# A change to a kernel

A Trainium2 kernel in raw Bass for eight cores. Each change is traced through the code before it is run; then its result is given, and at the end why.

## The inputs

From the reference program:

~~~python
kernel_name = 'mk_prb_d1_jaxref_1024_563fd7'
~~~

The reference program's inputs, by name, type and shape, before any split over the cores:

~~~text
L0_attn_x: float32 [8, 8192, 1024]
L0_attn_Wp: float32 [1024, 3072]
L0_attn_bp: float32 [3072]
L0_attn_Wu: float32 [1024, 1024]
L0_attn_bu: float32 [1024]
L0_attn_Wo: float32 [1024, 1024]
L0_attn_bo: float32 [1024]
L0_ffn_slot_init: float32 [64, 1024]
L0_ffn_w1: float32 [2048, 512]
L0_ffn_b1: float32 [512]
L0_ffn_w2: float32 [512, 64]
L0_ffn_b2: float32 [64]
L0_ffn_tau: float32 [1]
L0_ffn_Wih: float32 [3072, 1024]
L0_ffn_Whh: float32 [3072, 1024]
L0_ffn_bih: float32 [3072]
L0_ffn_bhh: float32 [3072]
L0_ffn_wq: float32 [1024, 256]
L0_ffn_bq: float32 [256]
L0_ffn_wk: float32 [1024, 256]
L0_ffn_bk: float32 [256]
L0_ffn_wv: float32 [1024, 1024]
L0_ffn_bv: float32 [1024]
L0_ffn_ln_g: float32 [1024]
L0_ffn_ln_b: float32 [1024]
L0_ffn_wvp: float32 [1024, 1024]
L0_ffn_bvp: float32 [1024]
L0_ffn_wo: float32 [1024, 1024]
L0_ffn_bo: float32 [1024]
~~~

## The kernel

This version passes the check below. Parts that the changes do not touch are left out, as marked.

~~~python
import numpy as np
import ml_dtypes
from contextlib import ExitStack
import concourse.bass as bass
import concourse.mybir as mybir
from concourse.bass_utils import run_bass_kernel_spmd
from concourse.hw_specs import get_activation_tables
def _act_set_idx(nc, funcs):
    for idx, fs in enumerate(get_activation_tables(nc.m.arch).values()):
        if all(f in fs for f in funcs):
            return idx
    raise ValueError(f"no activation table set contains {funcs}")
def _load_tab(eng, idx):
    return eng.add_instruction(mybir.InstLoadActFuncSet(
        name=eng.bass.get_next_instruction_name(),
        act_func_set_id=idx, ins=[], outs=[]))
F32 = mybir.dt.float32
BF16 = mybir.dt.bfloat16
AF = mybir.ActivationFunctionType
ALU = mybir.AluOpType
AX = mybir.AxisListType
T = 8192
TP = 512
NPH = T // TP
TPT = TP // 128
ND = 8
EPS = 1e-5
DQS = float(256 ** -0.5)
ORDER = [NPH - 2, NPH - 1] + list(range(NPH - 2))
NSPILL = NPH - 2
ROUTE = [max(10 + 6 * p, 8 * (p - 2) + 2) for p in range(NPH)]
NORM = {1: 3}
NORM.update((q, max(11 + 6 * (q - 2), 8 * (q - 3) + 4)) for q in range(2, NPH))
GH = (5, 7, 9)
NXB = 5
NYB = 5
BIAS_SEL = [((0, 6), 64), ((1, 7), 64), ((2, 8), 64), ((3, 9), 64),
            ((10,), 64), ((11,), 64),
            ((4,), 64), ((5,), 64),
            ((12,), 64), ((13,), 64),
            ((14, 16), 128), ((15, 17), 128)]
BIAS_ROWS = 18
CPACK = 64 + 128 + 57 + 64
BIAS_OFF = [sum(w for _, w in BIAS_SEL[:i]) for i in range(len(BIAS_SEL) + 1)]
SEMS = (
    ["ld_const", "ld_rows", "ld_w1t", "ld_w1s", "ld_w2", "ld_s0", "ld_bias"]
    + [f"ld_wp{j}" for j in range(ND)]
    + ["ld_x0", "ld_x1", "ld_xf0", "ld_xf1", "ld_xf2", "st_ys0", "st_ys1"]
    + [f"ld_cw{i}" for i in range(2)] + ["ld_xw0", "ld_xw1", "ld_tw", "ld_fw", "ld_wqk", "ld_wv",
                                         "ld_wvp", "ld_wo2", "ld_Wo"]
    + [f"ld_xo{i}" for i in range(NXB)] + [f"ld_ys{i}" for i in range(NYB)]
    + [f"st_o{i}" for i in range(NXB)]
    + ["pe_s0T", "pe_bh", "pe_xT", "pe_h", "pe_l", "pe_slot", "pe_aT", "pe_w", "pe_k", "pe_u",
       "pe_gh", "pe_den", "pe_siT", "pe_gi", "pe_snT", "pe_qk", "pe_sc", "pe_atT", "pe_v",
       "pe_c", "pe_st", "pe_yT", "pe_svT", "pe_svw", "pe_o"]
    + ["ve_pre", "ve_s0f", "ve_smf", "ve_biash", "ve_mom", "ve_xnf", "ve_l", "ve_max8",
       "ve_alpha", "ve_b", "ve_ys", "ve_gh", "ve_den", "ve_si", "ve_sif", "ve_rz", "ve_nin",
       "ve_snew", "ve_snf", "ve_scmax", "ve_attn", "ve_atT", "ve_y", "ve_yvar", "ve_y0",
       "ve_ylnf", "ve_svT", "ve_add"]
    + ["se_tau", "se_ln", "se_rs", "se_exps", "se_hf", "se_aT", "se_g", "se_s",
       "se_rz", "se_n", "se_qk", "se_scexp", "se_v", "se_yst", "se_yrst", "se_svw"]
)
def turns(p):
    return 64 * ((p - 2) // 3 + 1)
def w_bank(g):
    return g % 4
def sync_program(sy, t, sem):
    def load_x(p):
        for h in range(2):
            if p >= 1:
                sy.wait_ge(sem["se_ln"], 4 * (p - 1) + 2 * h + 2)
            sy.dma_start(out=t.x_sl[:, h, :, :],
                         in_=t.i_x[p * TP + h * 256:p * TP + (h + 1) * 256, :]
                         .rearrange("(n p) d -> p n d", p=128)).then_inc(sem[f"ld_x{h}"], 16)
    def transpose_xn(p):
        sy.wait_ge(sem["se_ln"], 4 * p + 4)
        if p >= 3:
            sy.wait_ge(sem["pe_u"], (p - 2) * ND)
            sy.wait_ge(sem["pe_h"], (p - 2) * 4)
        for i in range(TPT):
            sy.dma_start_transpose(out=t.xn_f[:, p % 3, :, i * 128:(i + 1) * 128],
                                   in_=t.xn_tm[:, p % 3, i, :]).then_inc(sem[f"ld_xf{p % 3}"], 16)
    load_x(0)
    sy.dma_start(out=t.cpack, in_=t.i_cpack).then_inc(sem["ld_const"], 16)
    sy.wait_ge(sem["ld_wp1"], 16)
    load_x(1)
    sy.dma_start(out=t.bias_s, in_=t.i_sel).then_inc(sem["ld_rows"], 16)
    sy.dma_start(out=t.s0_h[0:64, :], in_=t.i_slot[:, 0:512]).then_inc(sem["ld_rows"], 16)
    sy.dma_start(out=t.s0_h[64:128, :], in_=t.i_slot[:, 512:1024]).then_inc(sem["ld_rows"], 16)
    load_x(2)
    for J in range(NPH * ND):
        ph, j = divmod(J, ND)
        for q in range(2, NPH):
            if NORM[q] + 3 == J:
                transpose_xn(q)
                if q + 1 < NPH:
                    load_x(q + 1)
        if j == ND - 1 and ph < NSPILL:
            sy.wait_ge(sem["ve_ys"], ph * ND + ND)
            sy.dma_start(out=t.d_ys[ph], in_=t.ys[:, ph % 2, :, :]).then_inc(
                sem[f"st_ys{ph % 2}"], 16)
    def load_xo(n):
        q = ORDER[n]
        for h in range(2):
            sy.dma_start(out=t.xo[n % NXB][:, 2 * h:2 * h + 2, :],
                         in_=t.i_x[q * TP + h * 256:q * TP + (h + 1) * 256, :]
                         .rearrange("(n p) d -> p n d", p=128)).then_inc(
                sem[f"ld_xo{n % NXB}"], 16)
    def load_ys(n):
        sy.dma_start(out=t.yo[n % NYB], in_=t.d_ys[ORDER[n]]).then_inc(sem[f"ld_ys{n % NYB}"], 16)
    sy.wait_ge(sem["st_ys0"], 16 * (NSPILL // 2))
    sy.wait_ge(sem["st_ys1"], 16 * (NSPILL // 2))
    sy.wait_ge(sem["pe_v"], 1)
    load_xo(0)
    load_ys(4)
    sy.wait_ge(sem["pe_u"], NPH * ND)
    load_xo(1)
    sy.wait_ge(sem["pe_svT"], 1)
    load_ys(2)
    load_xo(2)
    load_ys(3)
    load_xo(3)
    sy.wait_ge(sem["pe_svw"], 1)
    load_xo(4)
    for n in range(5, NPH):
        sy.wait_ge(sem["pe_o"], (n - NYB) * TPT + TPT)
        load_ys(n)
        sy.wait_ge(sem[f"st_o{n % NXB}"], 64 * (n // NXB))
        load_xo(n)
    for i in range(NXB):
        sy.wait_ge(sem[f"st_o{i}"], 64 * len(range(i, NPH, NXB)))
def gpsimd_program(gp, t, sem):
    gp.dma_start(out=t.s0_bf[0:64, :], in_=t.i_slot[:, 0:512]).then_inc(sem["ld_s0"], 16)
    gp.dma_start(out=t.s0_bf[64:128, :], in_=t.i_slot[:, 512:1024]).then_inc(sem["ld_s0"], 16)
    gp.wait_ge(sem["ld_x0"], 16)
    for j in range(ND):
        if j >= 2:
            gp.wait_ge(sem[f"ld_wp{j - 2}"], 16)
        gp.dma_start(out=t.wp[:, j], in_=t.i_wp_pk[:, j * 3072:(j + 1) * 3072]).then_inc(
            sem[f"ld_wp{j}"], 16)
    gp.wait_ge(sem["ld_wp6"], 16)
    gp.dma_start(out=t.cw[:, 0], in_=t.i_w1s_pk.rearrange("p (k f) -> p k f", k=ND)).then_inc(
        sem["ld_w1s"], 16)
    gp.dma_start(out=t.w1t, in_=t.i_w1t_pk.rearrange("p (k f) -> p k f", k=ND)).then_inc(
        sem["ld_w1t"], 16)
    gp.dma_start(out=t.w2, in_=t.i_w2_pk.rearrange("p (k f) -> p k f", k=4)).then_inc(
        sem["ld_w2"], 16)
    gp.dma_start(out=t.bias_t[0:6, :], in_=t.i_bih.rearrange("(a b) -> a b", a=6)).then_inc(
        sem["ld_bias"], 16)
    gp.dma_start(out=t.bias_t[6:12, :], in_=t.i_bhh.rearrange("(a b) -> a b", a=6)).then_inc(
        sem["ld_bias"], 16)
    gp.dma_start(out=t.bias_t[12:14, :], in_=t.i_bv.rearrange("(a b) -> a b", a=2)).then_inc(
        sem["ld_bias"], 16)
    gp.dma_start(out=t.bias_t[14:16, :], in_=t.i_bo.rearrange("(a b) -> a b", a=2)).then_inc(
        sem["ld_bias"], 16)
    gp.dma_start(out=t.bias_t[16:18, :], in_=t.i_bof.rearrange("(a b) -> a b", a=2)).then_inc(
        sem["ld_bias"], 16)
    def jt(ap, i):
        return ap.rearrange("p (jt k f) -> p jt k f", jt=6, k=ND)[:, i]
    def pair(ap, i):
        for f in range(2):
            gp.dma_start(out=t.cw[:, f], in_=jt(ap, 2 * i + f)).then_inc(sem[f"ld_cw{f}"], 16)
    gp.wait_ge(sem["pe_bh"], 1)
    gp.wait_ge(sem["ld_xf0"], turns(3))
    pair(t.i_Whh_pk, 0)
    gp.wait_ge(sem["pe_gh"], 1)
    gp.wait_ge(sem["ld_xf1"], turns(7))
    pair(t.i_Whh_pk, 1)
    gp.wait_ge(sem["pe_gh"], 2)
    gp.wait_ge(sem["ld_xf0"], turns(9))
    pair(t.i_Whh_pk, 2)
    gp.wait_ge(sem["pe_gh"], 3)
    gp.wait_ge(sem["ld_xf1"], turns(10))
    pair(t.i_Wih_pk, 0)
    gp.wait_ge(sem["pe_slot"], 14)
    gp.wait_ge(sem["ld_xf2"], turns(14))
    gp.dma_start(out=t.tw, in_=jt(t.i_Wih_pk, 4)).then_inc(sem["ld_tw"], 16)
    gp.wait_ge(sem["se_ln"], NPH * 4)
    gp.wait_ge(sem["ld_xf0"], turns(15))
    for i in range(2):
        gp.dma_start(out=t.xw[:, i], in_=jt(t.i_Wih_pk, 2 + i)).then_inc(sem[f"ld_xw{i}"], 16)
    gp.wait_ge(sem["pe_h"], NPH * 4)
    gp.dma_start(out=t.wqk[:, :, 0:256], in_=t.i_wq_pk.rearrange("p (k f) -> p k f", k=ND)
                 ).then_inc(sem["ld_wqk"], 16)
    gp.dma_start(out=t.wqk[:, :, 256:512], in_=t.i_wk_pk.rearrange("p (k f) -> p k f", k=ND)
                 ).then_inc(sem["ld_wqk"], 16)
    gp.wait_ge(sem["pe_u"], 14 * ND)
    gp.dma_start(out=t.xn_f[:, 1], in_=jt(t.i_Wih_pk, 5)).then_inc(sem["ld_fw"], 16)
    wv = t.i_wv_pk.rearrange("p (k f c) -> p k f c", k=ND, f=2)
    gp.wait_ge(sem["pe_slot"], 15)
    gp.dma_start(out=t.wv[0], in_=wv[:, :, 0]).then_inc(sem["ld_wv"], 16)
    gp.wait_ge(sem["pe_slot"], NPH)
    gp.dma_start(out=t.wv[1], in_=wv[:, :, 1]).then_inc(sem["ld_wv"], 16)
    gp.wait_ge(sem["pe_gi"], 3)
    gp.dma_start(out=t.wvp, in_=t.i_wvp_pk.rearrange("p (k f) -> p k f", k=ND)).then_inc(
        sem["ld_wvp"], 16)
    gp.dma_start(out=t.wo2, in_=t.i_wo2_pk.rearrange("p (k f) -> p k f", k=ND)).then_inc(
        sem["ld_wo2"], 16)
    gp.wait_ge(sem["pe_u"], 15 * ND)
    gp.dma_start(out=t.Wo, in_=t.i_Wo_pk.rearrange("p (k f) -> p k f", k=ND)).then_inc(
        sem["ld_Wo"], 16)
def tensor_program(pe, t, sem):
    W, X, S = t.bank[0:4], t.bank[5:8], t.bank[4]
    Xb = [x.bitcast(BF16) for x in X]
    def xn_transposes(p, i):
        if 4 * p + i >= 2:
            pe.wait_ge(sem["ve_xnf"], 4 * p + i - 1)
        pe.wait_ge(sem["se_ln"], 4 * p + i + 1)
        for k in range(ND):
            mm = pe.transpose(Xb[i % 2][:, k * 128:(k + 1) * 128],
                              t.xn_tm[:, p, i, k * 128:(k + 1) * 128], t.ident)
        mm.then_inc(sem["pe_xT"], 1)
    def slot_init_T():
        pe.wait_ge(sem["ld_s0"], 32)
        for c in range(4):
            mm = pe.transpose(Xb[2][:, c * 128:(c + 1) * 128], t.s0_bf[:, c * 128:(c + 1) * 128],
                              t.ident)
        mm.then_inc(sem["pe_s0T"], 1)
    def slot_mean():
        pe.wait_ge(sem["ld_w1s"], 16)
        pe.wait_ge(sem["ve_smf"], 1)
        for jh in range(4):
            for k in range(ND):
                mm = pe.matmul(X[1][:, jh:jh + 1], t.cw[:, 0, k, jh * 128:(jh + 1) * 128],
                               t.sm_fb[:, k % 4, k // 4:k // 4 + 1], start=(k == 0),
                               stop=(k == ND - 1))
        mm.then_inc(sem["pe_bh"], 1)
    def slots(p):
        pe.wait_ge(sem["ve_alpha"], p + 1)
        for i in range(TPT):
            for f in range(2):
                mm = pe.matmul(S[f * 64:(f + 1) * 64, :], t.al_bf[:, i, :],
                               t.xn_tm[:, p % 3, i, f * 512:(f + 1) * 512],
                               start=(p == 0 and i == 0), stop=(p == NPH - 1 and i == TPT - 1))
        mm.then_inc(sem["pe_slot"], 1)
        pe.wait_ge(sem["se_hf"], p * 4 + 3)
        if p in GH:
            pe.wait_ge(sem["ve_gh"], GH.index(p) + 1)
        for a in range(2):
            mm = pe.transpose(Xb[1][:, a * 128:(a + 1) * 128],
                              t.al_bf[:, 2 * a:2 * a + 2, :].rearrange("p a s -> p (a s)"),
                              t.ident)
        mm.then_inc(sem["pe_aT"], 1)
    def xn_landed(p):
        if p < 2:
            pe.wait_ge(sem["ve_xnf"], 4 * p + 4)
        else:
            pe.wait_ge(sem[f"ld_xf{p % 3}"], turns(p))
    def hidden(p, jh):
        if jh == 0:
            if p == 0:
                pe.wait_ge(sem["ld_w1t"], 16)
                pe.wait_ge(sem["ve_s0f"], 1)
            else:
                pe.wait_ge(sem["se_hf"], p * 4)
            xn_landed(p)
        elif jh == 1:
            if p >= 1:
                pe.wait_ge(sem["ve_l"], p)
        elif jh == 2:
            if p == 0:
                pe.wait_ge(sem["ve_biash"], 1)
            else:
                pe.wait_ge(sem["se_aT"], p)
        else:
            pe.wait_ge(sem["se_hf"], p * 4 + 1)
        x = (2, 0, 1, 2)[jh]
        for k in range(ND):
            mm = pe.matmul(X[x], t.w1t[:, k, jh * 128:(jh + 1) * 128], t.xn_f[:, p % 3, k, :],
                           start=(k == 0), stop=(k == ND - 1))
        mm.then_inc(sem["pe_h"], 1)
    def logits(p):
        if p == 0:
            pe.wait_ge(sem["ld_w2"], 16)
        pe.wait_ge(sem["se_hf"], p * 4 + 4)
        for i in range(TPT):
            for kh in range(4):
                mm = pe.matmul(X[0][:, i * 64:(i + 1) * 64], t.h_f[:, kh, i * 128:(i + 1) * 128],
                               t.w2[:, kh, :], start=(kh == 0), stop=(kh == 3))
        mm.then_inc(sem["pe_l"], 1)
    def gate_group(ph, j, c):
        g = ph * 24 + 3 * j + c
        if ph == 0 and c == 0:
            pe.wait_ge(sem[f"ld_wp{j}"], 16)
        if j == 0 and c == 0:
            xn_landed(ph)
        if g >= 4:
            pe.wait_ge(sem[("se_g", "se_s", "ve_b")[(g - 4) % 3]], (g - 4) // 3 + 1)
        for k in range(ND):
            mm = pe.matmul(W[w_bank(g)], t.wp[:, j].rearrange("p (c k m) -> p c k m", c=3, k=ND)[:, c, k],
                           t.xn_f[:, ph % 3, k, :], start=(k == 0), stop=(k == ND - 1))
        mm.then_inc(sem[("pe_w", "pe_k", "pe_u")[c]], 1)
    def bias(ps, which, stop=True):
        rows, w = BIAS_SEL[which]
        return pe.matmul(ps, t.bias_s[:, BIAS_OFF[which]:BIAS_OFF[which] + w], t.bias_t,
                         start=False, stop=stop)
    def slot_hidden(gate):
        pe.wait_ge(sem["se_hf"], GH[gate] * 4 + 3)
        if gate == 0:
            pe.wait_ge(sem["ld_bias"], 16 * 5)
# ... lines 301 to 311 left out
    def st_den():
        pe.wait_ge(sem["ve_den"], 1)
        pe.wait_ge(sem["ve_l"], NPH)
        pe.matmul(X[0][:, 0:1], t.pair_m, t.den, start=True, stop=True).then_inc(sem["pe_den"], 1)
    def st_si_T():
        pe.wait_ge(sem["ve_si"], 1)
        for c in range(4):
            mm = pe.transpose(Xb[1][:, c * 128:(c + 1) * 128], t.tb[:, c * 128:(c + 1) * 128], t.ident)
        mm.then_inc(sem["pe_siT"], 1)
# ... lines 321 to 342 left out
    def st_snew_T():
        pe.wait_ge(sem["ve_snew"], 1)
        for c in range(4):
            mm = pe.transpose(Xb[0][:, c * 128:(c + 1) * 128], t.tb[:, c * 128:(c + 1) * 128], t.ident)
        mm.then_inc(sem["pe_snT"], 1)
    def st_qk():
        pe.wait_ge(sem["ve_snf"], 1)
        pe.wait_ge(sem["ld_wqk"], 32)
        for m in range(2):
            for dq in range(2):
                for k in range(ND):
                    mm = pe.matmul(X[1][:, m * 128 + dq * 64:m * 128 + (dq + 1) * 64],
                                   t.wqk[:, k, m * 256 + dq * 128:m * 256 + (dq + 1) * 128],
                                   t.snf[:, k % 4, (k // 4) * 64:(k // 4 + 1) * 64],
                                   start=(k == 0), stop=(k == ND - 1))
        mm.then_inc(sem["pe_qk"], 1)
    def st_scores():
        pe.wait_ge(sem["se_qk"], 1)
        for dq in range(2):
            mm = pe.matmul(X[2][0:64, 0:64], t.q_bf[:, dq, :], t.k_bf[:, dq, :],
                           start=(dq == 0), stop=(dq == 1))
        mm.then_inc(sem["pe_sc"], 1)
    def st_v():
        pe.wait_ge(sem["ld_wv"], 32)
        for k in range(ND):
            for f in range(2):
                pe.matmul(X[0][f * 64:(f + 1) * 64, :],
                          t.snf[:, k % 4, (k // 4) * 64:(k // 4 + 1) * 64],
                          t.wv[f][:, k, :], start=(k == 0), stop=False)
        for f in range(2):
            mm = bias(X[0][f * 64:(f + 1) * 64, :], 8 + f)
        mm.then_inc(sem["pe_v"], 1)
    def st_attn_T():
        pe.wait_ge(sem["ve_attn"], 1)
        pe.transpose(Xb[2][:, 0:64], t.attn[:, :, :].rearrange("p a s -> p (a s)"),
                     t.ident[0:64, 0:64]).then_inc(sem["pe_atT"], 1)
    def st_comm():
        pe.wait_ge(sem["ve_atT"], 1)
        pe.wait_ge(sem["se_v"], 1)
        pe.matmul(X[1][0:64, :], t.attnT[0:64, :], t.v_bf[0:64, :], start=True, stop=True)
        pe.matmul(X[2][64:128, :], t.attnT[64:128, :], t.v_bf[64:128, :],
                  start=True, stop=True).then_inc(sem["pe_c"], 1)
    def st_y_stats():
        pe.wait_ge(sem["se_yst"], 1)
        pe.matmul(X[0][:, 0:2], t.pair_m, t.yst, start=True, stop=True).then_inc(sem["pe_st"], 1)
    def st_y_T():
        pe.wait_ge(sem["ve_y0"], 1)
        for c in range(4):
            mm = pe.transpose(Xb[1][:, c * 128:(c + 1) * 128], t.tb[:, c * 128:(c + 1) * 128], t.ident)
        mm.then_inc(sem["pe_yT"], 1)
    def st_sv():
        pe.wait_ge(sem["ve_ylnf"], 1)
        pe.wait_ge(sem["ld_wvp"], 16)
        for f in range(ND):
            for k in range(ND):
                mm = pe.matmul(X[2][:, f * 64:(f + 1) * 64], t.wvp[:, k, f * 128:(f + 1) * 128],
                               t.fT[:, k % 4, (k // 4) * 64:(k // 4 + 1) * 64],
                               start=(k == 0), stop=(k == ND - 1))
        mm.then_inc(sem["pe_svT"], 1)
    def st_svw():
        pe.wait_ge(sem["ve_svT"], 1)
        pe.wait_ge(sem["ld_wo2"], 16)
        for f in range(2):
            for k in range(ND):
                pe.matmul(X[1 + f], t.svT[:, k, :], t.wo2[:, k, f * 512:(f + 1) * 512],
                          start=(k == 0), stop=False)
            mm = bias(X[1 + f], 10 + f)
        mm.then_inc(sem["pe_svw"], 1)
# ... lines 411 to 456 left out
                    elif g == 3:
                        st_v()
                    elif g == 8:
                        st_attn_T()
                    elif g == 10:
                        st_comm()
                    elif g == 14:
                        st_y_stats()
                    elif g == 20:
                        st_y_T()
                    elif g == 23:
                        st_sv()
    def out_ys(n, i):
        if n == 0 and i == 0:
            pe.wait_ge(sem["ld_Wo"], 16)
            pe.wait_ge(sem["se_s"], NPH * ND)
        if n == 0 and i == 1:
            pe.wait_ge(sem["ve_b"], NPH * ND)
        if n == 0 and i == 3:
            pe.wait_ge(sem["se_svw"], 1)
        if n == 1 and i == 0:
            pe.wait_ge(sem["ve_ys"], NPH * ND)
        if n >= 2 and i == 0:
            pe.wait_ge(sem[f"ld_ys{n % NYB}"], 16 * len(range(n % NYB if n % NYB >= 2 else n % NYB + NYB,
                                                              n + 1, NYB)))
        if n >= 1:
            pe.wait_ge(sem["ve_add"], (n - 1) * TPT + i + 1)
        for k in range(ND):
            for f in range(2):
                pe.matmul(t.bank[2 * i + f], t.yo[n % NYB][:, k, i * 128:(i + 1) * 128],
                          t.Wo[:, k, f * 512:(f + 1) * 512], start=(k == 0), stop=False)
    def out_slots(n, a):
        q = ORDER[n]
        for f in range(2):
            for b in range(2):
                mm = pe.matmul(t.bank[4 * a + 2 * b + f],
                               t.alT[b * 64:(b + 1) * 64, (2 * q + a) * 128:(2 * q + a + 1) * 128],
                               t.svw[b * 64:(b + 1) * 64, f * 512:(f + 1) * 512],
                               start=False, stop=True)
                if f == 1:
                    mm.then_inc(sem["pe_o"], 1)
    for n in range(NPH):
        out_ys(n, 0)
        out_ys(n, 1)
        if n == 0:
            st_svw()
            out_ys(n, 2)
            pe.wait_ge(sem["se_svw"], 1)
        out_slots(n, 0)
        if n > 0:
            out_ys(n, 2)
        out_ys(n, 3)
        out_slots(n, 1)
def vector_program(ve, t, sem):
    W, X, S = t.bank[0:4], t.bank[5:8], t.bank[4]
    Xb = [x.bitcast(BF16) for x in X]
    def stats(q, i):
        ve.wait_ge(sem[f"ld_x{i // 2}"], 16 * (q + 1))
        for c in range(2):
            ve.bn_stats(t.bn[:, i, c, :], t.x_sl[:, i // 2, i % 2, c * 512:(c + 1) * 512])
        ve.drain()
        ve.bn_aggr(t.mv[:, i, :], t.bn[:, i, :, :].rearrange("p c s -> p (c s)"))
    def moments(q, i0, i1):
        if q >= 1:
            ve.wait_ge(sem["se_rs"], q + 1)
        ve.drain()
        ve.tensor_scalar(t.nm[:, i0:i1], t.mv[:, i0:i1, 0], -1.0, None, ALU.mult)
        ve.tensor_scalar(t.vv[:, i0:i1], t.mv[:, i0:i1, 1], EPS, None, ALU.add).then_inc(
            sem["ve_mom"], 1)
    def xn_feature(p, i):
        ve.wait_ge(sem["pe_xT"], 4 * p + i + 1)
        ve.tensor_copy(t.xn_f[:, p, :, i * 128:(i + 1) * 128],
                       Xb[i % 2].rearrange("p (k n) -> p k n", k=ND)).then_inc(sem["ve_xnf"], 1)
    def constants():
        ve.wait_ge(sem["se_tau"], 1)
        ve.wait_ge(sem["ld_const"], 16)
        ve.tensor_scalar(t.invc, t.invc, 0.1, None, ALU.add)
        ve.tensor_scalar(t.bpk2, t.bpk2, -2.0, None, ALU.mult)
        ve.tensor_scalar(t.bq_c, t.bq_c, DQS, None, ALU.mult)
        ve.drain()
        ve.reciprocal(t.invc, t.invc)
        ve.drain()
        ve.tensor_scalar(t.b2_b, t.b2_b, t.invc, None, ALU.mult).then_inc(sem["ve_pre"], 1)
    def slot_mean():
        ve.wait_ge(sem["pe_s0T"], 1)
        ve.tensor_copy(t.s0f.rearrange("p c s -> p (c s)"), Xb[2][:, 0:512]).then_inc(
            sem["ve_s0f"], 1)
        ve.drain()
        ve.reduce_sum(t.sm_f, t.s0f.rearrange("p c (h s) -> p c h s", h=2), axis=AX.X)
        ve.drain()
        ve.tensor_scalar(t.sm_fb, t.sm_f, 1.0 / 64.0, None, ALU.mult).then_inc(sem["ve_smf"], 1)
    def hidden_bias():
        ve.wait_ge(sem["pe_bh"], 1)
        ve.tensor_add(t.bias_h, X[1][:, 0:4], t.b1_c).then_inc(sem["ve_biash"], 1)
    def top8(p):
        ve.wait_ge(sem["pe_l"], p + 1)
        ve.scalar_tensor_tensor(t.l_sb, X[0][:, 0:TPT * 64].rearrange("p (i s) -> p i s", i=TPT),
                                t.invc, t.b2_b[:, None, :].to_broadcast([128, TPT, 64]),
                                ALU.mult, ALU.add).then_inc(sem["ve_l"], 1)
        ve.drain()
        for i in range(TPT):
            ve.max(out=t.m18[:, i, :], in_=t.l_sb[:, i, :])
        ve.drain()
        ve.tensor_scalar(t.m1n, t.m18[:, :, 0], -1.0, None, ALU.mult).then_inc(sem["ve_max8"], 1)
    def alpha(p):
        ve.wait_ge(sem["se_exps"], p + 1)
        if p >= 1:
            ve.wait_ge(sem["pe_aT"], p)
        for i in range(TPT):
            ve.scalar_tensor_tensor(t.e_al[:, i, :], t.l_sb[:, i, :], t.m18[:, i, 7:8],
                                    t.e_al[:, i, :], ALU.is_ge, ALU.mult)
        ve.drain()
        ve.reduce_sum(t.alns, t.e_al, axis=AX.X)
        ve.drain()
        ve.reciprocal(t.alns, t.alns)
        ve.drain()
        for i in range(TPT):
            al = ve.tensor_scalar(t.al_bf[:, i, :], t.e_al[:, i, :], t.alns[:, i:i + 1], None,
                                  ALU.mult)
        al.then_inc(sem["ve_alpha"], 1)
    def recurrence(ph, j):
        g = ph * 24 + 3 * j + 2
        ve.wait_ge(sem["se_s"], ph * ND + j + 1)
        ve.drain()
        ve.scalar_tensor_tensor(t.a_sb, t.g_sb[:, j % 2, :], -2.0, t.s2_sb[:, j % 2, :],
                                ALU.mult, ALU.mult)
        ve.wait_ge(sem["pe_u"], ph * ND + j + 1)
        ve.scalar_tensor_tensor(t.b_sb, W[w_bank(g)], t.bu_c[:, j:j + 1], t.g_sb[:, j % 2, :],
                                ALU.add, ALU.mult).then_inc(sem["ve_b"], 1)
        ve.drain()
        ve.tensor_scalar(t.a_sb, t.a_sb, 1.0, None, ALU.add)
        if j == 0 and 2 <= ph and ph - 2 < NSPILL:
            ve.wait_ge(sem[f"st_ys{ph % 2}"], 16 * (ph // 2))
        ve.drain()
        ve.tensor_tensor_scan(t.ys[:, ph % 2, j, :], t.a_sb, t.b_sb,
                              0.0 if ph == 0 else t.ys[:, (ph - 1) % 2, j, TP - 1:TP],
                              ALU.mult, ALU.add).then_inc(sem["ve_ys"], 1)
    def gh_copy(gate):
        ve.wait_ge(sem["pe_gh"], gate + 1)
        ve.tensor_copy(t.gh[:, gate, :], X[1]).then_inc(sem["ve_gh"], 1)
    def st_den():
        ve.wait_ge(sem["se_aT"], NPH)
        ve.reduce_sum(t.den, t.den_p, axis=AX.X).then_inc(sem["ve_den"], 1)
    def st_si():
        ve.wait_ge(sem["pe_den"], 1)
        ve.tensor_scalar(t.den_r, X[0][:, 0:1], 1e-8, None, ALU.add)
        ve.drain()
        ve.reciprocal(t.den_r, t.den_r)
        ve.wait_ge(sem["pe_slot"], NPH)
        ve.drain()
        ve.tensor_scalar(t.tb, S, t.den_r, None, ALU.mult).then_inc(sem["ve_si"], 1)
    def st_si_f():
        ve.wait_ge(sem["pe_siT"], 1)
        ve.tensor_copy(t.fT.rearrange("p c s -> p (c s)"), Xb[1][:, 0:512]).then_inc(
            sem["ve_sif"], 1)
    def st_rz(gate):
        ve.wait_ge(sem["pe_gi"], gate + 1)
        ve.tensor_add(t.rz[:, gate, :], X[gate], t.gh[:, gate, :]).then_inc(sem["ve_rz"], 1)
    def st_n():
        ve.wait_ge(sem["se_rz"], 1)
        ve.tensor_mul(t.rz[:, 0, :], t.rz[:, 0, :], t.gh[:, 2, :])
        ve.wait_ge(sem["pe_gi"], 3)
        ve.drain()
        ve.tensor_add(t.rz[:, 0, :], t.rz[:, 0, :], X[2]).then_inc(sem["ve_nin"], 1)
    def st_snew():
        ve.wait_ge(sem["se_n"], 1)
        ve.wait_ge(sem["ld_rows"], 16 * 3)
        ve.tensor_sub(t.snew, t.s0_h, t.n_g)
        ve.drain()
        ve.tensor_mul(t.snew, t.snew, t.rz[:, 1, :])
        ve.drain()
        ve.tensor_add(t.snew, t.snew, t.n_g)
        ve.drain()
        ve.tensor_copy(t.tb, t.snew).then_inc(sem["ve_snew"], 1)
    def st_snew_f():
        ve.wait_ge(sem["pe_snT"], 1)
        ve.tensor_copy(t.snf.rearrange("p c s -> p (c s)"), Xb[0][:, 0:512]).then_inc(
            sem["ve_snf"], 1)
    def st_max():
        ve.wait_ge(sem["pe_sc"], 1)
        ve.reduce_max(t.scm, X[2][0:64, 0:64], axis=AX.X)
        ve.drain()
        ve.tensor_scalar(t.scm, t.scm, -1.0, None, ALU.mult).then_inc(sem["ve_scmax"], 1)
    def st_attn():
        ve.wait_ge(sem["se_scexp"], 1)
        ve.reciprocal(t.scs, t.scs)
        ve.drain()
        ve.tensor_scalar(t.attn[:, 0, :], t.sc, t.scs, None, ALU.mult)
        ve.tensor_scalar(t.attn[:, 1, :], t.sc, t.scs, None, ALU.mult).then_inc(sem["ve_attn"], 1)
    def st_attn_T():
        ve.wait_ge(sem["pe_atT"], 1)
        ve.tensor_copy(t.attnT, Xb[2][:, 0:64]).then_inc(sem["ve_atT"], 1)
    def st_y():
        ve.wait_ge(sem["pe_c"], 1)
        ve.tensor_add(t.snew[0:64, :], X[1][0:64, :], t.snew[0:64, :])
        ve.tensor_add(t.snew[64:128, :], X[2][64:128, :], t.snew[64:128, :]).then_inc(
            sem["ve_y"], 1)
    def st_var():
        ve.wait_ge(sem["pe_st"], 1)
        ve.tensor_scalar(t.ymu, X[0][:, 0:1], 1.0 / 1024.0, None, ALU.mult)
        ve.tensor_scalar(t.yvar, X[0][:, 1:2], 1.0 / 1024.0, EPS, ALU.mult, ALU.add)
        ve.drain()
        ve.tensor_mul(t.ytmp, t.ymu, t.ymu)
        ve.drain()
        ve.tensor_sub(t.yvar, t.yvar, t.ytmp).then_inc(sem["ve_yvar"], 1)
    def st_y0():
        ve.wait_ge(sem["se_yrst"], 1)
        ve.scalar_tensor_tensor(t.ymu, t.ymu, -1.0, t.yrst, ALU.mult, ALU.mult)
        ve.drain()
        ve.tensor_scalar(t.tb, t.snew, t.yrst, t.ymu, ALU.mult, ALU.add).then_inc(sem["ve_y0"], 1)
    def st_y_f():
        ve.wait_ge(sem["pe_yT"], 1)
        for k in range(ND):
            c, h = k % 4, k // 4
            yl = ve.tensor_scalar(t.fT[:, c, h * 64:(h + 1) * 64],
                                  Xb[1][:, c * 128 + h * 64:c * 128 + (h + 1) * 64],
                                  t.lng_c[:, k:k + 1], t.lnb_c[:, k:k + 1], ALU.mult, ALU.add)
        yl.then_inc(sem["ve_ylnf"], 1)
    def st_sv():
        ve.wait_ge(sem["pe_svT"], 1)
        for f in range(ND):
            for d in range(2):
                sv = ve.tensor_scalar(t.svT[:, f, d * 64:(d + 1) * 64],
                                      X[2][:, f * 64:(f + 1) * 64], t.bvp_c[:, f:f + 1], None,
                                      ALU.add)
        sv.then_inc(sem["ve_svT"], 1)
    for h in range(2):
        stats(0, 2 * h)
        stats(0, 2 * h + 1)
        moments(0, 2 * h, 2 * h + 2)
    constants()
    for i in range(TPT):
        xn_feature(0, i)
    for ph in range(NPH):
        for j in range(ND):
            J = ph * ND + j
            if J == 7:
                xn_feature(1, 2)
                xn_feature(1, 3)
            recurrence(ph, j)
            if J == 0:
                slot_mean()
            if J == 6:
                xn_feature(1, 0)
                xn_feature(1, 1)
            if J == 8:
                hidden_bias()
            if J - 2 in ROUTE:
                top8(ROUTE.index(J - 2))
            if J - 4 in ROUTE:
                alpha(ROUTE.index(J - 4))
                if ROUTE.index(J - 4) in GH:
                    gh_copy(GH.index(ROUTE.index(J - 4)))
            for q in range(1, NPH):
                if NORM[q] == J:
                    stats(q, 0)
                    stats(q, 1)
                elif NORM[q] + 1 == J:
                    stats(q, 2)
                    stats(q, 3)
                    moments(q, 0, TPT)
            if ph == NPH - 2:
                if j == 0:
                    st_den()
                elif j == 1:
                    st_si()
                elif j == 2:
                    st_si_f()
                elif j == 4:
                    st_rz(0)
                    st_rz(1)
                elif j == 5:
                    st_n()
                    st_snew()
                elif j == 6:
                    st_snew_f()
            if ph == NPH - 1:
                if j == 0:
                    st_max()
                elif j == 1:
                    st_attn()
                elif j == 2:
                    st_attn_T()
                elif j == 3:
                    st_y()
                elif j == 4:
                    st_var()
                elif j == 5:
                    st_y0()
                elif j == 6:
                    st_y_f()
                elif j == 7:
                    st_sv()
    for n in range(NPH):
        for i in range(TPT):
            if i == 0:
                ve.wait_ge(sem[f"ld_xo{n % NXB}"], 32 * (n // NXB + 1))
            ve.wait_ge(sem["pe_o"], n * TPT + i + 1)
            ve.tensor_add(t.xo[n % NXB][:, i, :], t.pair[i], t.xo[n % NXB][:, i, :]).then_inc(
                sem["ve_add"], 1)
def scalar_program(se, t, sem, cfg):
    TAB_LNEXP, TAB_SIG, TAB_GELU = cfg["tab_lnexp"], cfg["tab_sig"], cfg["tab_gelu"]
    W, X, S = t.bank[0:4], t.bank[5:8], t.bank[4]
    Xb = [x.bitcast(BF16) for x in X]
    def rstd(q, i0, i1):
        se.wait_ge(sem["ve_mom"], q + 2 if q >= 1 else i1 // 2)
        if q >= 1:
            se.drain()
        se.activation(t.lv[:, i0:i1], t.vv[:, i0:i1], AF.Ln)
        se.drain()
        se.activation(t.sr[:, i0:i1], t.lv[:, i0:i1], AF.Exp, scale=-0.5)
        se.drain()
        for i in range(i0, i1):
            rs = se.activation(t.smrn[:, i:i + 1], t.nm[:, i:i + 1], AF.Identity,
                               scale=t.sr[:, i:i + 1])
        rs.then_inc(sem["se_rs"], 1)
    def normalize(q, i0, i1):
        if q >= 3:
            se.wait_ge(sem["pe_slot"], q - 2)
        se.drain()
        for i in range(i0, i1):
            se.activation(t.xn_tm[:, q % 3, i, :], t.x_sl[:, i // 2, i % 2, :], AF.Identity,
                          bias=t.smrn[:, i:i + 1], scale=t.sr[:, i:i + 1]).then_inc(
                sem["se_ln"], 1)
    def exps(p):
        se.wait_ge(sem["ve_max8"], p + 1)
        if p >= 1:
            se.wait_ge(sem["ve_alpha"], p)
        for i in range(TPT):
            ex = se.activation(t.e_al[:, i, :], t.l_sb[:, i, :], AF.Exp, bias=t.m1n[:, i:i + 1])
        ex.then_inc(sem["se_exps"], 1)
    def gelu(p):
        _load_tab(se, TAB_GELU)
        for jh, x in enumerate((2, 0, 1, 2)):
            se.wait_ge(sem["pe_h"], p * 4 + jh + 1)
            if jh == 0:
                if p == 0:
                    se.wait_ge(sem["ve_biash"], 1)
                else:
                    se.wait_ge(sem["pe_l"], p)
            se.activation(t.h_f[:, jh, :], X[x], AF.Gelu, bias=t.bias_h[:, jh:jh + 1]).then_inc(
                sem["se_hf"], 1)
        _load_tab(se, TAB_SIG)
    def alpha_T(p):
        se.wait_ge(sem["pe_aT"], p + 1)
        se.activation(t.alT[:, 2 * p * 128:(2 * p + 2) * 128], Xb[1][:, 0:256], AF.Identity,
                      accum_out=t.den_p[:, p:p + 1]).then_inc(sem["se_aT"], 1)
    def gates(ph, j):
        g = ph * 24 + 3 * j
        if g == 0:
            se.wait_ge(sem["ve_pre"], 1)
        se.wait_ge(sem["pe_w"], ph * ND + j + 1)
        if g >= 6:
            se.wait_ge(sem["ve_b"], ph * ND + j - 1)
        se.activation(t.g_sb[:, j % 2, :], W[w_bank(g)], AF.Sigmoid, bias=t.bpw[:, j:j + 1]
                      ).then_inc(sem["se_g"], 1)
        se.wait_ge(sem["pe_k"], ph * ND + j + 1)
        se.activation(t.s2_sb[:, j % 2, :], W[w_bank(g + 1)], AF.Sigmoid,
                      bias=t.bpk2[:, j:j + 1], scale=-2.0).then_inc(sem["se_s"], 1)
    def st_rz():
        se.wait_ge(sem["ve_rz"], 2)
        se.activation(t.rz[:, :, :], t.rz[:, :, :], AF.Sigmoid).then_inc(sem["se_rz"], 1)
    def st_n():
        se.wait_ge(sem["ve_nin"], 1)
        se.activation(t.n_g, t.rz[:, 0, :], AF.Tanh).then_inc(sem["se_n"], 1)
    def st_qk():
        se.wait_ge(sem["pe_qk"], 1)
        for dq in range(2):
            se.activation(t.q_bf[:, dq, :], X[1][:, dq * 64:(dq + 1) * 64], AF.Identity,
                          bias=t.bq_c[:, dq:dq + 1], scale=DQS)
            kk = se.activation(t.k_bf[:, dq, :], X[1][:, 128 + dq * 64:128 + (dq + 1) * 64],
                               AF.Identity, bias=t.bk_c[:, dq:dq + 1])
        kk.then_inc(sem["se_qk"], 1)
    def st_exp():
        se.wait_ge(sem["ve_scmax"], 1)
        _load_tab(se, TAB_LNEXP)
        se.activation(t.sc, X[2][0:64, 0:64], AF.Exp, bias=t.scm, accum_out=t.scs).then_inc(
            sem["se_scexp"], 1)
        _load_tab(se, TAB_SIG)
    def st_v():
        se.wait_ge(sem["pe_v"], 1)
        se.activation(t.v_bf, X[0], AF.Identity).then_inc(sem["se_v"], 1)
    def st_y_stats():
        se.wait_ge(sem["ve_y"], 1)
        se.activation(t.dump, t.snew, AF.Identity, accum_out=t.yst[:, 0:1])
        se.drain()
        se.activation(t.dump, t.snew, AF.Square, accum_out=t.yst[:, 1:2]).then_inc(
            sem["se_yst"], 1)
    def st_y_rstd():
        se.wait_ge(sem["ve_yvar"], 1)
        _load_tab(se, TAB_LNEXP)
        se.activation(t.ytmp, t.yvar, AF.Ln)
        se.drain()
        se.activation(t.yrst, t.ytmp, AF.Exp, scale=-0.5).then_inc(sem["se_yrst"], 1)
        _load_tab(se, TAB_SIG)
    def st_svw():
        se.wait_ge(sem["pe_svw"], 1)
        se.activation(t.svw[:, 0:512], X[1], AF.Identity)
        se.activation(t.svw[:, 512:1024], X[2], AF.Identity).then_inc(sem["se_svw"], 1)
    _load_tab(se, TAB_LNEXP)
    for h in range(2):
        rstd(0, 2 * h, 2 * h + 2)
        normalize(0, 2 * h, 2 * h + 2)
    _load_tab(se, TAB_SIG)
    se.wait_ge(sem["ld_const"], 16)
    se.activation(t.invc, t.tau_b, AF.Abs).then_inc(sem["se_tau"], 1)
    for ph in range(NPH):
        for j in range(ND):
            J = ph * ND + j
            gates(ph, j)
            if J - 6 in ROUTE:
                alpha_T(ROUTE.index(J - 6))
            if J - 1 in ROUTE:
                gelu(ROUTE.index(J - 1))
            new_exps = J - 4 in ROUTE
            new_rstd = [q for q in NORM if NORM[q] + 2 == J]
            if new_exps or new_rstd:
                _load_tab(se, TAB_LNEXP)
                if new_exps:
                    exps(ROUTE.index(J - 4))
                for q in new_rstd:
                    rstd(q, 0, TPT)
                _load_tab(se, TAB_SIG)
            for q in range(1, NPH):
                if NORM[q] + 3 == J:
                    normalize(q, 0, TPT)
            if ph == NPH - 2:
                if j == 5:
                    st_rz()
                    st_n()
            if ph == NPH - 1:
                if j == 0:
                    st_qk()
                elif j == 1:
                    st_exp()
                    st_v()
                elif j == 4:
                    st_y_stats()
                elif j == 5:
                    st_y_rstd()
    st_svw()
    for n in range(NPH):
        for i in range(TPT):
            se.wait_ge(sem["ve_add"], n * TPT + i + 1)
            se.dma_start(out=t.o_out[ORDER[n] * TP + i * 128:ORDER[n] * TP + (i + 1) * 128, :],
                         in_=t.xo[n % NXB][:, i, :]).then_inc(sem[f"st_o{n % NXB}"], 16)
class Tensors:
    pass
def build_nc():
    nc = bass.Bass("TRN2", target_bir_lowering=False)
    cfg = {
        "tab_lnexp": _act_set_idx(nc, {AF.Ln, AF.Exp, AF.Identity, AF.Square}),
        "tab_sig": _act_set_idx(nc, {AF.Sigmoid, AF.Tanh, AF.Identity, AF.Square, AF.Abs}),
        "tab_gelu": _act_set_idx(nc, {AF.Gelu, AF.Identity}),
    }
    t = Tensors()
    def din(name, shape, dtype=F32):
        return nc.dram_tensor(name, shape, dtype, kind="ExternalInput").ap()
    t.i_x = din("x", [T, 1024])
    t.i_wp_pk = din("wp_pk", [128, ND * 3072])
    t.i_Wo_pk = din("Wo_pk", [128, 8 * 1024])
    t.i_bo = din("bo", [1024])
    t.i_slot = din("slot_init", [64, 1024])
    t.i_w1s_pk = din("w1s_pk", [128, 8 * 512])
    t.i_w1t_pk = din("w1t_pk", [128, 8 * 512])
    t.i_w2_pk = din("w2_pk", [128, 4 * 64])
    t.i_Wih_pk = din("Wih_pk", [128, 6 * 8 * 512])
    t.i_Whh_pk = din("Whh_pk", [128, 6 * 8 * 512])
    t.i_bih = din("bih", [3072])
    t.i_bhh = din("bhh", [3072])
    t.i_wq_pk = din("wq_pk", [128, 8 * 256])
    t.i_wk_pk = din("wk_pk", [128, 8 * 256])
    t.i_wv_pk = din("wv_pk", [128, 8 * 1024])
    t.i_bv = din("bv", [1024])
    t.i_wvp_pk = din("wvp_pk", [128, 8 * 1024])
    t.i_wo2_pk = din("wo2_pk", [128, 8 * 1024])
    t.i_bof = din("bof", [1024])
    t.i_cpack = din("cpack", [128, CPACK])
    t.i_sel = din("bias_sel", [BIAS_ROWS, BIAS_OFF[-1]], BF16)
    t.o_out = nc.dram_tensor("out", [T, 1024], F32, kind="ExternalOutput").ap()
    d_ys = nc.dram_tensor("ys_out", [NSPILL, 128, ND, TP], BF16, kind="Internal").ap()
    t.d_ys = [d_ys[i] for i in range(NSPILL)]
    size = {F32: 4, BF16: 2}
    place = {"next": 16512}
    def at(name, shape, dtype, offset):
        return nc.alloc_sbuf_tensor_at("sb_" + name, shape, dtype, offset=offset)
    def region(nbytes):
        off = place["next"]
        place["next"] = off + (nbytes + 31) // 32 * 32
        return off
    def new(name, shape, dtype):
        n = size[dtype]
        for s in shape[1:]:
            n *= s
        return at(name, shape, dtype, region(n))
# ... lines 952 to 960 left out
    t.wqk = at("wqk", [128, ND, 512], BF16, r_w1t)
    t.xn_tm = at("xn_tm", [128, 3, TPT, 1024], BF16, r_tm)
    t.tw = at("tw", [128, ND, 512], BF16, r_tm + 8192)[:]
    t.wv = [at("wv0", [128, ND, 512], BF16, r_tm + 16384)[:],
            at("wv1", [128, ND, 512], BF16, r_tm)[:]]
    t.x_sl = at("x_sl", [128, 2, 2, 1024], F32, r_xr)
    t.xw = at("xw", [128, 2, ND, 512], BF16, r_xr)
    t.wo2 = at("wo2", [128, ND, 1024], BF16, r_xr)[:]
# ... lines 969 to 1015 left out
    def col(name, n, p=128):
        used[0] += n
        return cols[0:p, used[0] - n:used[0]]
# ... lines 1019 to 1040 left out
    t.alns = col("alns", TPT)
    t.sr = col("sr", TPT)
    t.smrn = col("smrn", TPT)
    t.den = col("den", 1)
    t.den_r = col("den_r", 1)
# ... lines 1046 to 1055 left out
    with ExitStack() as ctx:
        ps = [ctx.enter_context(nc.psum_tensor(f"ps{i}", [128, 1024], F32)) for i in range(4)]
        t.pair = [p[:, :] for p in ps]
        t.bank = [ps[b // 2][:, (b % 2) * 512:(b % 2 + 1) * 512] for b in range(8)]
        sem = {name: ctx.enter_context(nc.semaphore(name)) for name in SEMS}
        with nc.Block() as block:
            @block.sync
            def _(eng):
                sync_program(eng, t, sem)
            @block.gpsimd
            def _(eng):
                gpsimd_program(eng, t, sem)
            @block.tensor
            def _(eng):
                tensor_program(eng, t, sem)
            @block.vector
            def _(eng):
                vector_program(eng, t, sem)
            @block.scalar
            def _(eng):
                scalar_program(eng, t, sem, cfg)
    return nc
def make_in_maps(inputs, n_cores=8):
    x = np.ascontiguousarray(np.asarray(inputs["L0_attn_x"], dtype=np.float32))
    def f32(v):
        return np.ascontiguousarray(np.asarray(inputs[v], np.float32))
    def pk(a, k):
        return np.ascontiguousarray(
            a.reshape(k, 128, -1).transpose(1, 0, 2).reshape(128, -1))
    def cpk(a, k):
        return np.ascontiguousarray(a.reshape(k, 128).T)
    def jtpk(a):
        return np.ascontiguousarray(
            a.reshape(8, 128, 6, 512).transpose(1, 2, 0, 3).reshape(128, -1))
# ... lines 1090 to 1098 left out
    words = [np.eye(128, dtype=ml_dtypes.bfloat16).view(np.float32),
             np.tile(np.eye(64, dtype=np.float32), (2, 2)),
# ... lines 1101 to 1127 left out
def kernel(**inputs):
    nc = build_nc()
    res = run_bass_kernel_spmd(nc, make_in_maps(inputs), core_ids=list(range(8)))
    out = np.stack([r["out"] for r in res.results], axis=0)
    return out.astype(np.float32)
~~~

## The check

Each version is built for the chip and then run in the instruction-level simulator with its race detector on. The run must end, and the outputs must be finite and agree with the reference within bounds. A version can fail by a data race, a semaphore race, a deadlock, NaN or inf, wrong values, a read of memory that it has not written, or a refusal by the build. The simulator fills memory that was never written with NaN and refuses most reads of bytes that still belong to an earlier tile. The race detector takes semaphore waits and drains, with what follows from them, as order. Queue order serves between TensorE's matmuls and transposes, except in the row-tile case below; on another engine it does not order a compute instruction's write after an earlier compute instruction's read, whatever the distance. It also counts as data races, when nothing orders them, two engines on one PSUM bank and 32-partition quadrant, reads included; two matmuls from different row tiles of one tiling mode into one bank and quadrant; and two Pool instructions in which different Q7 cores both read or both write the same 16 partitions, the cores being counted from each operand's start partition. A wait on an engine's compute instruction covers its earlier compute instructions. Most reads of SBUF or PSUM bytes last written under another tensor's name are refused, padding included.

## Change 1, to the kernel above

~~~diff
--- before.py
+++ after.py
@@ -57,7 +57,7 @@
        "ve_alpha", "ve_b", "ve_ys", "ve_gh", "ve_den", "ve_si", "ve_sif", "ve_rz", "ve_nin",
        "ve_snew", "ve_snf", "ve_scmax", "ve_attn", "ve_atT", "ve_y", "ve_yvar", "ve_y0",
        "ve_ylnf", "ve_svT", "ve_add"]
-    + ["se_tau", "se_ln", "se_rs", "se_exps", "se_hf", "se_aT", "se_g", "se_s",
+    + ["se_tau", "xn_done", "se_rs", "se_exps", "se_hf", "se_aT", "se_g", "se_s",
        "se_rz", "se_n", "se_qk", "se_scexp", "se_v", "se_yst", "se_yrst", "se_svw"]
 )
 def turns(p):
@@ -68,12 +68,12 @@
     def load_x(p):
         for h in range(2):
             if p >= 1:
-                sy.wait_ge(sem["se_ln"], 4 * (p - 1) + 2 * h + 2)
+                sy.wait_ge(sem["xn_done"], 4 * (p - 1) + 2 * h + 2)
             sy.dma_start(out=t.x_sl[:, h, :, :],
                          in_=t.i_x[p * TP + h * 256:p * TP + (h + 1) * 256, :]
                          .rearrange("(n p) d -> p n d", p=128)).then_inc(sem[f"ld_x{h}"], 16)
     def transpose_xn(p):
-        sy.wait_ge(sem["se_ln"], 4 * p + 4)
+        sy.wait_ge(sem["xn_done"], 4 * p + 4)
         if p >= 3:
             sy.wait_ge(sem["pe_u"], (p - 2) * ND)
             sy.wait_ge(sem["pe_h"], (p - 2) * 4)
@@ -175,7 +175,7 @@
     gp.wait_ge(sem["pe_slot"], 14)
     gp.wait_ge(sem["ld_xf2"], turns(14))
     gp.dma_start(out=t.tw, in_=jt(t.i_Wih_pk, 4)).then_inc(sem["ld_tw"], 16)
-    gp.wait_ge(sem["se_ln"], NPH * 4)
+    gp.wait_ge(sem["xn_done"], NPH * 4)
     gp.wait_ge(sem["ld_xf0"], turns(15))
     for i in range(2):
         gp.dma_start(out=t.xw[:, i], in_=jt(t.i_Wih_pk, 2 + i)).then_inc(sem[f"ld_xw{i}"], 16)
@@ -205,7 +205,7 @@
     def xn_transposes(p, i):
         if 4 * p + i >= 2:
             pe.wait_ge(sem["ve_xnf"], 4 * p + i - 1)
-        pe.wait_ge(sem["se_ln"], 4 * p + i + 1)
+        pe.wait_ge(sem["xn_done"], 4 * p + i + 1)
         for k in range(ND):
             mm = pe.transpose(Xb[i % 2][:, k * 128:(k + 1) * 128],
                               t.xn_tm[:, p, i, k * 128:(k + 1) * 128], t.ident)
@@ -523,6 +523,14 @@
         ve.tensor_scalar(t.nm[:, i0:i1], t.mv[:, i0:i1, 0], -1.0, None, ALU.mult)
         ve.tensor_scalar(t.vv[:, i0:i1], t.mv[:, i0:i1, 1], EPS, None, ALU.add).then_inc(
             sem["ve_mom"], 1)
+    def normalize(q):
+        ve.wait_ge(sem["se_rs"], q + 2)
+        if q >= 3:
+            ve.wait_ge(sem["pe_slot"], q - 2)
+        for i in range(TPT):
+            ve.tensor_scalar(t.xn_tm[:, q % 3, i, :], t.x_sl[:, i // 2, i % 2, :],
+                             t.sr[:, i:i + 1], t.smrn[:, i:i + 1], ALU.mult, ALU.add).then_inc(
+                sem["xn_done"], 1)
     def xn_feature(p, i):
         ve.wait_ge(sem["pe_xT"], 4 * p + i + 1)
         ve.tensor_copy(t.xn_f[:, p, :, i * 128:(i + 1) * 128],
@@ -711,6 +719,8 @@
                 if NORM[q] == J:
                     stats(q, 0)
                     stats(q, 1)
+                elif NORM[q] + 3 == J:
+                    normalize(q)
                 elif NORM[q] + 1 == J:
                     stats(q, 2)
                     stats(q, 3)
@@ -761,6 +771,7 @@
     def rstd(q, i0, i1):
         se.wait_ge(sem["ve_mom"], q + 2 if q >= 1 else i1 // 2)
         if q >= 1:
+            se.wait_ge(sem["xn_done"], 4 * q)
             se.drain()
         se.activation(t.lv[:, i0:i1], t.vv[:, i0:i1], AF.Ln)
         se.drain()
@@ -770,14 +781,12 @@
             rs = se.activation(t.smrn[:, i:i + 1], t.nm[:, i:i + 1], AF.Identity,
                                scale=t.sr[:, i:i + 1])
         rs.then_inc(sem["se_rs"], 1)
-    def normalize(q, i0, i1):
-        if q >= 3:
-            se.wait_ge(sem["pe_slot"], q - 2)
+    def normalize_first(i0, i1):
         se.drain()
         for i in range(i0, i1):
-            se.activation(t.xn_tm[:, q % 3, i, :], t.x_sl[:, i // 2, i % 2, :], AF.Identity,
+            se.activation(t.xn_tm[:, 0, i, :], t.x_sl[:, i // 2, i % 2, :], AF.Identity,
                           bias=t.smrn[:, i:i + 1], scale=t.sr[:, i:i + 1]).then_inc(
-                sem["se_ln"], 1)
+                sem["xn_done"], 1)
     def exps(p):
         se.wait_ge(sem["ve_max8"], p + 1)
         if p >= 1:
@@ -856,7 +865,7 @@
     _load_tab(se, TAB_LNEXP)
     for h in range(2):
         rstd(0, 2 * h, 2 * h + 2)
-        normalize(0, 2 * h, 2 * h + 2)
+        normalize_first(2 * h, 2 * h + 2)
     _load_tab(se, TAB_SIG)
     se.wait_ge(sem["ld_const"], 16)
     se.activation(t.invc, t.tau_b, AF.Abs).then_inc(sem["se_tau"], 1)
@@ -877,9 +886,6 @@
                 for q in new_rstd:
                     rstd(q, 0, TPT)
                 _load_tab(se, TAB_SIG)
-            for q in range(1, NPH):
-                if NORM[q] + 3 == J:
-                    normalize(q, 0, TPT)
             if ph == NPH - 2:
                 if j == 5:
                     st_rz()
~~~

### Trace

1. Hunks in the diff's order.
- `SEMS`: `se_ln` becomes `xn_done`.
- `sync_program`: `load_x` and `transpose_xn` wait on `xn_done` with the old numbers.
- `gpsimd_program`: the wait before the `t.xw` loads is on `xn_done` at `NPH * 4` = 64.
- `tensor_program`: `xn_transposes` waits on `xn_done` at `4 * p + i + 1`.
- `vector_program`: a new `normalize(q)` reads `x_sl`, `sr`, `smrn`, writes `xn_tm[:, q % 3]`, and increments `xn_done` four times.
- Vector loop: `normalize(q)` runs at `NORM[q] + 3 == J`.
- `scalar_program`: `rstd` gains a wait `xn_done >= 4 * q`; `normalize` becomes `normalize_first` for q = 0 only; its calls for q >= 1 go.

2. The rename. `sem["se_ln"]` stood in `load_x`, `transpose_xn`, the GpSimd wait, `xn_transposes` and the old `normalize`. All printed uses are replaced. The omitted tensor lines 301-311, 321-342 and 411-456 could name it, but nothing printed suggests so.

3. Can two engines' increments of `xn_done` meet one wait? ScalarE gives 1 to 4 through `normalize_first(0, 2)` and `normalize_first(2, 4)`. VectorE gives 5 to 8 in `normalize(1)` after `ve.wait_ge(sem["se_rs"], q + 2)`, that is 3. `se_rs` reaches 1 and 2 in the two halves of `rstd(0, ...)` and 3 only in `rstd(1, 0, 4)`, which first executes `se.wait_ge(sem["xn_done"], 4 * q)`, that is 4. So all four ScalarE increments have happened before the first VectorE one. A middle value: `normalize(5)` waits `se_rs >= 7`, and the seventh increment is `rstd(5)`. The last: `normalize(15)` waits 17, the increment of `rstd(15)`. The two producers are kept apart.

4. Operands of the new instruction. `ve.tensor_scalar(xn_tm, x_sl, sr, smrn, mult, add)` has an fp32 SBUF input, a bf16 SBUF output and two `[128, 1]` pointer scalars. The Trainium skill's page on DVE scalar operands asks that two pointer scalars share a dtype; `t.sr` and `t.smrn` are both cut by `col` from the one `cols` tensor, so they do. The arithmetic x·sr + smrn is the ScalarE `scale`/`bias` form, with `smrn` = −mean·rstd. The value is the same up to rounding.

5. Are `sr` and `smrn` safe against the next overwrite? `rstd(2)` rewrites them after `xn_done >= 8`, and the eighth increment is the last `tensor_scalar` of `normalize(1)`. The read side waits on `se_rs`, attached to the last ScalarE activation, which covers the earlier Exp. Both directions hold.

6. Buffer reuse. `normalize(3)` writes `xn_tm[:, 0]` after `pe_slot >= 1`, the completion of `slots(0)`'s matmul reads. The crossbar DMA that reads a slot signals `ld_xf`, and `hidden(p)` waits for that through `xn_landed(p)` when p >= 2; the logits of p, then `ve_alpha`, then `slots(p)` follow it. So `pe_slot` also covers the DMA read. `x_sl`: `load_x(2)` waits `xn_done` 6 and 8, and these cover the earlier `bn_stats` reads on the same engine. `normalize` reads data whose `ld_x0`/`ld_x1` were waited for by `stats` on this queue.

7. Placement on the VectorE queue. `NORM[1]` = 3, so `stats(1, 0)` and `stats(1, 1)` run at J = 3, `stats(1, 2)`, `stats(1, 3)` and `moments(1)` at J = 4, and `normalize(1)` at J = 6. For q = 2, `NORM` = 11 and `normalize` is at 14; for q = 15, `NORM` = max(89, 100) = 100 and it is at 103, inside the 128 trips. The `elif` order does no harm, since the three values of J differ for one q.

8. What else does the trip J = 6 hold on VectorE? In code order: `recurrence(0, 6)`; then `if J == 6: xn_feature(1, 0); xn_feature(1, 1)`; then the `ROUTE` tests; then the loop over q, where `NORM[1] + 3 == 6` calls `normalize(1)`. Thus both `xn_feature` calls stand ahead of `normalize(1)` on the same in-order queue.

Question: does `xn_feature(1, 0)` need something that `normalize(1)` makes? It begins `ve.wait_ge(sem["pe_xT"], 4 * p + i + 1)` with p = 1, i = 0, so the value is 5. `pe_xT` is incremented in the printed code by `mm.then_inc(sem["pe_xT"], 1)` at the end of `xn_transposes`, once per call. Four calls serve phase 0: the waits of `xn_feature(0, 0..3)` are at 1 to 4. The fifth increment comes from `xn_transposes(1, 0)`, which starts with `pe.wait_ge(sem["xn_done"], 4 * p + i + 1)`, also 5.

Who takes `xn_done` to 5? ScalarE stops at 4 after `normalize_first(2, 4)`. The only other producer is `normalize(1)` on VectorE, which is behind the stalled wait. So VectorE waits for TensorE's fifth transpose set, TensorE waits for VectorE's first normalized tile of phase 1, and VectorE cannot reach it.

9. Can any other path release the cycle? In the old code ScalarE ran `normalize(1, 0, 4)` at its own J = 6, independent of VectorE's queue past `ve_mom`, so TensorE got its value while VectorE waited. That block is deleted, and no printed line gives a substitute. The call sites of `xn_transposes` are in the omitted lines 411-456, but the wait is inside the function, so moving the call cannot raise `xn_done` to 5. A repeated phase-0 call could only supply a wrong transpose and would miscount the later waits.

10. Does anything fail before that trip? `recurrence(0, 0..6)` and `slot_mean` at J = 0 are untouched. `rstd(1)` runs on ScalarE at J = 5 after `ve_mom >= 3`: `moments(0)` gives 1 and 2, `moments(1)` at J = 4 gives 3. Its new wait for 4 is met by ScalarE's own earlier increments. Up to J = 6 no moved access has run, so no new race has been reached. `load_x(2)` on the sync queue also stands at `xn_done >= 6`, and ScalarE later stalls for lack of VectorE progress; both follow from the same cycle.

11. Weighing. Semaphore ownership, scalar-column reuse, slot reuse and operand legality all close. The one fault is step 8: at J = 6 `xn_feature(1, 0)` waits on `pe_xT >= 5`, which depends on `normalize(1)` issued later on the same queue. It does not depend on timing, so every schedule meets it. The forecast is a hang in phase 0, with VectorE and TensorE waiting on each other.

Verdict before the run: it deadlocks (chance of passing: 2 in 100).

### Result

The version deadlocked.

~~~text
DeadlockException: Deadlock detected!
simulate(): machine quiescent with 5 timeline(s) still parked — deadlock:
  Core 0: PE waits for DVE, DVE waits for PE.
  Core 0: PE is stuck at I-688 (EventSemaphore, just before kernel.py:210): xn_done (Sem202) is 4 and must be >= 5. DVE I-6759 (TensorScalarPtr, kernel.py:531) would add 1, but comes 5 instructions after I-6754, where DVE is stuck; 59 more instructions would add to it.
  Core 0: DVE is stuck at I-6754 (EventSemaphore, just before kernel.py:536): pe_xT (Sem150) is 4 and must be >= 5. PE I-696 (Matmult, kernel.py:210) would add 1, but comes 8 instructions after I-688, where PE is stuck; 3 more instructions would add to it.
  Core 0: PL is stuck at I-401 (EventSemaphore, just before kernel.py:162): pe_bh (Sem149) is 0 and must be >= 1. PE I-806 (Matmult, kernel.py:224) would add 1, but comes 118 instructions after I-688, where PE is stuck.
  Core 0: SP is stuck at I-114 (EventSemaphore, just before kernel.py:72): xn_done (Sem202) is 4 and must be >= 6. DVE I-6759 (TensorScalarPtr, kernel.py:531) would add 1, but comes 5 instructions after I-6754, where DVE is stuck; 59 more instructions would add to it.
  Core 0: ACT is stuck at I-8982 (EventSemaphore, just before kernel.py:823): pe_k (Sem156) is 7 and must be >= 8. PE I-715 (Matmult, kernel.py:290) would add 1, but comes 27 instructions after I-688, where PE is stuck; 120 more instructions would add to it.
~~~

## Trying a fix

Step 8 already found this. PE at I-688 is `xn_transposes(1, 0)`, with `xn_done` at 4 of 5; DVE at I-6754 is `xn_feature(1, 0)`, with `pe_xT` at 4 of 5. I-6759 is the first increment of `normalize(1)`, which must move ahead of both `xn_feature` calls at J = 6.

~~~diff
--- before.py
+++ after.py
@@ -706,4 +706,5 @@
                 slot_mean()
             if J == 6:
+                normalize(1)
                 xn_feature(1, 0)
                 xn_feature(1, 1)
@@ -720,5 +721,5 @@
                     stats(q, 0)
                     stats(q, 1)
-                elif NORM[q] + 3 == J:
+                elif q >= 2 and NORM[q] + 3 == J:
                     normalize(q)
                 elif NORM[q] + 1 == J:
~~~

`normalize(1)` needs `se_rs` at 3, which `rstd(1)` supplies at J = 5 from the moments of J = 4, so `xn_done` can reach 8 before `xn_feature(1, 0)` waits. The guard `q >= 2` keeps its count at four. Later phases transpose by DMA and do not need `xn_feature`. The remaining risk is a later wait or race that the hang hid, notably around the left-out tensor loop, but the buffer and semaphore orders close in the printed code. Chance of passing: 88 in 100.

The patched version passed the check.

The pass confirms that issuing `normalize(1)` ahead of both `xn_feature` calls at J = 6 ends the hang; the patched version was not run on a chip. The patch cures the fault and keeps `normalize` on VectorE for every q from 1. It gives up only the old place of `normalize(1)` at the end of that trip. The guard `q >= 2` was not tested alone. By the printed code, moving the `J == 6` block below the q loop would serve too.

## Why change 1 failed

The rule comes from the code and the message: a queue stopped at a wait cannot issue the increment that stands behind it. Before the change ScalarE ran `normalize(1, 0, TPT)` on its own queue, so VectorE could wait in `xn_feature(1, 0)` while the tile was made. The Trainium skill's page on debugging hangs names an unsatisfiable set of semaphore waits as a usual cause, and VectorE's queue is strict FIFO, so a chip would hang too (not run).

The trace in hindsight. Step 8 decided it, with step 9 showing that the deleted ScalarE block was the only independent producer. Step 9's remark on a repeated phase-0 call holds as reasoning, though the call sites are in left-out lines; the message shows TensorE already at the wait for 5 with `pe_xT` at 4. One detail of step 8 is false: `xn_transposes(1, 0)` does not start with the wait on `xn_done`. It first waits for `ve_xnf` at 3, which the calls of `xn_feature(0, i)` have met, so the cycle stands. Step 6 used an order of `logits` and `slots` whose call sites are left out. The pass of the patched version, which keeps the new `normalize`, bears out for the simulator what steps 3, 5 and 6 conclude about `xn_done`, `sr`, `smrn` and slot reuse. Step 2's doubt about a left-out use of `se_ln` also closes, since the build reached simulation.

To carry over. When work moves from one engine's queue to another, list the waits that stand ahead of it on the new queue and check that none needs, directly or through other engines, the semaphore count which the moved work itself produces.
